# A change to a kernel

A Trainium2 kernel in Tile. Each change is traced through the code before it is run; then its result is given, and at the end why.

## The inputs

From the reference program:

~~~python
kernel_name = 'mk_prb_d4_jaxref_r8_2ae51d'
~~~

The reference program's inputs, by name, type and shape:

~~~text
L0_attn_x: float32 [16, 256, 128]
L0_attn_log_A: float32 [128, 64]
L0_attn_B_param: float32 [128, 64]
L0_attn_C_param: float32 [128, 64]
L0_attn_D_param: float32 [128]
L0_attn_log_dt: float32 [128]
L0_attn_ln_gamma: float32 [128]
L0_attn_ln_beta: float32 [128]
L0_attn_W_out: float32 [128, 128]
L0_attn_b_out: float32 [128]
L0_ffn_ln_scale: float32 [128]
L0_ffn_ln_bias: float32 [128]
L0_ffn_gate_w: float32 [8, 128]
L0_ffn_Wg: float32 [8, 128, 256]
L0_ffn_Wu: float32 [8, 128, 256]
L0_ffn_Wd: float32 [8, 256, 128]
L0_ffn_sWg: float32 [128, 256]
L0_ffn_sWu: float32 [128, 256]
L0_ffn_sWd: float32 [256, 128]
L1_attn_Wq: float32 [128, 128]
L1_attn_Wk: float32 [128, 128]
L1_attn_Wv: float32 [128, 128]
L1_attn_Wo: float32 [128, 128]
L1_attn_bo: float32 [128]
L1_ffn_w_gate: int32 [384, 128]
L1_ffn_w_up: int32 [384, 128]
L1_ffn_w_down: int32 [128, 384]
L2_attn_Wq: float32 [128, 128]
L2_attn_bq: float32 [128]
L2_attn_Wk: float32 [128, 128]
L2_attn_bk: float32 [128]
L2_attn_Wv: float32 [128, 128]
L2_attn_bv: float32 [128]
L2_attn_Wo: float32 [128, 128]
L2_attn_bo: float32 [128]
L2_ffn_w1_w: float32 [512, 128]
L2_ffn_w1_s: float32 [512]
L2_ffn_w2_w: float32 [512, 128]
L2_ffn_w2_s: float32 [512]
L2_ffn_h1_w: float32 [512, 512]
L2_ffn_h1_s: float32 [512]
L2_ffn_h2_w: float32 [512, 512]
L2_ffn_h2_s: float32 [512]
L2_ffn_w3_w: float32 [128, 512]
L2_ffn_w3_s: float32 [128]
L3_attn_Wq: float32 [128, 128]
L3_attn_Wk: float32 [128, 128]
L3_attn_Wv: float32 [128, 128]
L3_attn_Wo: float32 [128, 128]
L3_ffn_cn_w1: float32 [128, 128]
L3_ffn_cn_b1: float32 [128]
L3_ffn_cn_w2: float32 [128, 64]
L3_ffn_cn_b2: float32 [64]
L3_ffn_cn_w3: float32 [64, 32]
L3_ffn_cn_b3: float32 [32]
L3_ffn_cn_w4: float32 [32, 1]
L3_ffn_cn_b4: float32 [1]
L3_ffn_gc_w1: float32 [128, 64]
L3_ffn_gc_b1: float32 [64]
L3_ffn_gc_w2: float32 [64, 32]
L3_ffn_gc_b2: float32 [32]
L3_ffn_gc_w3: float32 [32, 1]
L3_ffn_gc_b3: float32 [1]
L3_ffn_adaptive_range: float32 [1]
~~~

## The kernel

This version passes the check below. Parts that the changes do not touch are left out, as marked.

~~~python
from contextlib import ExitStack, contextmanager
import numpy as np
import concourse.bass as bass
import concourse.tile as tile
from concourse import mybir
from concourse._compat import with_exitstack
F32 = mybir.dt.float32
BF16 = mybir.dt.bfloat16
I32 = mybir.dt.int32
AF = mybir.ActivationFunctionType
ALU = mybir.AluOpType
AX = mybir.AxisListType
PSUM = bass.MemoryType.PSUM
DRAM = bass.MemoryType.DRAM
P = 128
B, S, D = 16, 256, 128
NBLK = 8
NT = 4
E = 8
EPS = 1e-5
ISQ = float(1.0 / np.sqrt(8.0))
NEG = -1e30
HALVES = (range(0, 4), range(4, 8))
SLOTS = 256
TILES = B * S // SLOTS + E - 1
CONST = dict(ident=128, bones=128, twist=128, hmask=2, hone=2, pick=128, after=64, before=64)
CONST0 = dict(fine=16, coarse=16, rank=8, upper=128, fills=8, lower=64, tileno=TILES, rowno=1)
PK0 = dict(log_a=64, bpar=64, cpar=64, log_dt=64, dpar=32, lns=1, lnb=1, gate=8, gamma=1, beta=1, wout=128, bout=128)
PK1 = dict(wq=256, wk=256, wv=128, wo=128)
# ... lines 30 to 36 stand in the diff
    for name, n in spec.items():
        out[name] = slice(at, at + n)
        at += n
    return out, at
@with_exitstack
def program(ctx: ExitStack, tc: tile.TileContext, x, consts, consts0, rows, pk0, w0s, w0e, pk1, pk1i, pk2, pk3, out):
    nc = tc.nc
    cp = ctx.enter_context(tc.tile_pool(name="keep", bufs=1))
    dp = ctx.enter_context(tc.tile_pool(name="dram", bufs=1, space=DRAM))
    psum = {}
    def bank(name):
        return psum["now"].tile([P, 512], F32, tag="ps", name=name)
# ... lines 49 to 51 left out
    def banks(singles, pairs):
        with ExitStack() as st:
            tag = f"{len(psum)}_{singles}"
            psum["now"] = st.enter_context(
                tc.tile_pool(name=f"ps{tag}", bufs=singles, space=PSUM, reuse_waits="tile")
            )
            if pairs:
                psum["pairs"] = st.enter_context(
                    tc.tile_pool(name=f"pp{tag}", bufs=pairs, space=PSUM, reuse_waits="tile")
                )
            psum[tag] = True
            yield
    order = mybir.DependencyInfo(mybir.DependencyClass.NoSync, mybir.DependencyReason.DATA)
    def load(pool, src, spec, name, dt=F32, eng=None, behind=None):
# ... lines 66 to 68 left out
        if behind:
            tc.add_manual_dep(d.ins, behind.ins.name, order, reason="not ahead of it")
        return {k: t[:, s] for k, s in cols.items()}
    X = [cp.tile([P, NT, D], F32, tag=f"x{i}", name=f"x{i}") for i in range(NBLK)]
    xv = x.rearrange("(i n p) d -> i p n d", p=P, n=NT)
    ov = out.rearrange("(i n p) d -> i p n d", p=P, n=NT)
    xin = [nc.sync.dma_start(out=X[0], in_=xv[0])]
    early = ctx.enter_context(ExitStack())
    wp = early.enter_context(tc.tile_pool(name="l0w", bufs=1))
    W0 = load(wp, pk0, PK0, "pk0", eng=nc.scalar)
    W0.update(load(wp, consts0, CONST0, "consts0", eng=nc.scalar))
    C = load(cp, consts, CONST, "consts", eng=nc.scalar)
    for i in range(1, NBLK):
        xin.append(nc.sync.dma_start(out=X[i], in_=xv[i]))
    row = cp.tile([P, 2, D], F32, tag="row", name="row")
    ident = C["ident"]
# ... lines 85 to 87 left out
    xT = [cp.tile([P, 512], F32, tag=f"xT{i}", name=f"xT{i}") for i in range(NBLK)]
    def mm(o, l, r, start=True, stop=True):
        nc.tensor.matmul(o, l, r, start=start, stop=stop)
    def inv_std(pool, mv, n, name):
        v = pool.tile([P, n], F32, tag="rvar", name=f"v_{name}")
        r = pool.tile([P, n], F32, tag="rstd", name=name)
        nc.gpsimd.tensor_tensor(v, mv[:, :, 1], power[:, 0:n], ALU.add)
        nc.gpsimd.tensor_tensor(r, v, power[:, 16 : 16 + n], ALU.pow)
        return r
# ... lines 97 to 101 left out
        for _ in range(3):
# ... lines 103 to 106 left out
    def stats(pool, src, mv, name):
        st = pool.tile([P, NT, 6], F32, tag="bst", name=name)
        for t in range(NT):
            nc.vector.bn_stats(st[:, t, :], src[:, t, :])
            nc.vector.bn_aggr(mv[:, t, :], st[:, t, :])
    def normalise(dst, src, mv, r, at):
        for t in range(NT):
            nc.vector.tensor_scalar(
                dst[:, t, :], src[:, t, :], mv[:, at + t, 0:1], r[:, at + t : at + t + 1],
                ALU.subtract, ALU.mult,
            )
    def transpose4(src, name):
        ps = bank(name)
        for t in range(NT):
            nc.tensor.transpose(ps[:, t * P : (t + 1) * P], src[:, t, :], ident)
        return ps
    negm = []
    for n in range(2):
        t = cp.tile([P, 4, 2, 4, 2, 16], F32, tag=f"negm{n}", name=f"negm{n}")
        nc.gpsimd.memset(t, 0.0)
        negm.append(t)
    vals = []
    for n in range(2):
        t = cp.tile([P, 8, 8, 2, 16], F32, tag=f"vals{n}", name=f"vals{n}")
        nc.gpsimd.memset(t, 0.0)
        for j in range(2):
            nc.gpsimd.memset(t[64 * j : 64 * j + 64, :, :, j, 8:9], 1.0)
        vals.append(t)
    pick, after, before = (cp.tile([P, n], BF16, tag=k, name=k) for k, n in (("pick", 128), ("after", 64), ("before", 64)))
    def norm_steps(pool, blocks, layer, into=None):
        n = len(blocks) * NT
# ... lines 138 to 145 stand in the diff
            yield
            ps = transpose4(t, f"xnT{layer}_{i}")
            nc.scalar.copy(xT[i], ps)
            yield
    with early, banks(8, 0), tc.tile_pool(name="l0", bufs=2) as sp:
        shared = wp.tile([P, 6, 128], F32, tag="shared", name="shared")
        nc.sync.dma_start(out=shared.rearrange("p a b -> p (a b)"), in_=w0s)
        nc.sync.dma_start(out=row, in_=rows)
        W1 = load(cp, pk1, PK1, "pk1", eng=nc.sync)
        ones2 = wp.tile([P, P], F32, tag="ones2", name="ones2")
        nc.vector.memset(ones2, 1.0)
        sync = mybir.DependencyInfo(mybir.DependencyClass.Sync, mybir.DependencyReason.DATA)
        Z = wp.tile([P, 3, B, D], F32, tag="Z", name="Z")
# ... lines 159 to 161 left out
        for hf in range(2):
            XS.append(dp.tile([TILES * SLOTS, D], F32, tag=f"XS{hf}", name=f"XS{hf}"))
            YS.append(dp.tile([TILES * SLOTS, D], F32, tag=f"YS{hf}", name=f"YS{hf}"))
            flat = XS[hf].rearrange("(p n) d -> p n d", p=P)
            n = TILES * SLOTS // P
            fills.append([(flat[:, k : min(k + B, n), :], zero[:, 0 : min(B, n - k), :]) for k in range(0, n, B)])
        HN = NBLK // 2 * NT
        N = NBLK * NT
        scatters = [[], []]
        xn = [wp.tile([P, NT, D], F32, tag=f"xn{i}", name=f"xn{i}") for i in range(NBLK)]
        small = lambda name, hf, *shape: sp.tile([P, *shape], F32, tag=name, name=f"{name}_{hf}")
        V = nc.vector
        mvs, lgs = {}, {}
        def clear(hf):
            for o, i in fills[hf]:
                zeroed[hf].append(nc.sync.dma_start(out=o, in_=i))
        def spread(hf, ns):
            if hf not in mvs:
                mvs[hf] = small("mv0", hf, HN, 2)
            for n in ns:
                stats(sp, X[HALVES[hf][n]], mvs[hf][:, n * NT : (n + 1) * NT, :], f"st0_{hf}{n}")
        def scales(hf):
            mv = mvs[hf]
            v = small("rv0", hf, 2, HN)
            V.tensor_scalar(v[:, 0], mv[:, :, 1], EPS, None, ALU.add)
# ... lines 187 to 197 left out
        def plain(hf, n, by_act):
            i = HALVES[hf][n]
            mv, r, _, off, _, _ = mvs[hf]
# ... lines 201 to 234 left out
        slots = cp.tile([P, 2, 2, HN], I32, tag="slots", name="slots")
        top = [cp.tile([P, N], F32, tag=f"m{k}", name=f"m{k}") for k in range(2)]
        rows_of = wp.tile([P, 2, TILES], I32, tag="rows", name="rows")
        def route(hf):
# ... lines 239 to 241 left out
            wide = lambda a: a.unsqueeze(2).to_broadcast([P, HN, E])
# ... lines 243 to 295 left out
            base = full("base")
# ... lines 297 to 318 left out
        def scatter(hf, n, k):
# ... lines 320 to 325 left out
            for z in zeroed[hf]:
                tc.add_manual_dep(d.ins, z.ins.name, sync, reason="zeros before slots")
# ... lines 328 to 427 left out
        def again(i):
            return wp.tile([P, NT, D], F32, tag=f"xn{i}", name=f"xn1_{i}")
        def shared_expert(i):
# ... lines 431 to 441 left out
            xf = X[i].rearrange("p t d -> p (t d)")
            nc.vector.tensor_tensor(xf, xf, py, ALU.add)
        jobs = [(hf, j) for hf in range(2) for j in range(TILES)]
        live, experts = {}, {}
# ... lines 446 to 468 left out
        def turn_slots(k):
# ... lines 470 to 473 left out
            v["xT"] = sp.tile([P, SLOTS], F32, tag="xsT", name=f"xsT{k}", bufs=3)
# ... lines 475 to 509 left out
        def mixed(i):
            po = bank(f"po0_{i}")
            for t in range(NT):
                mm(po[:, t * P : (t + 1) * P], yT[:, t % 2, 2 * i + t // 2, :], mix, t == 0, t == NT - 1)
            xf = X[i].rearrange("p t d -> p (t d)")
# ... lines 515 to 522 left out
        with tc.manual_schedule(engines=ordered):
# ... lines 524 to 569 left out
        with tc.manual_schedule(engines=ordered):
# ... lines 571 to 589 left out
        with tc.manual_schedule(engines=ordered):
# ... lines 591 to 605 left out
        with tc.manual_schedule(engines=ordered | {mybir.EngineType.Pool}):
# ... lines 607 to 613 left out
            for k in range(NJ):
# ... lines 615 to 629 left out
                if 0 <= n < 12:
                    combine(0, n)
                    if n == 7:
                        norms.append(norm_steps(sp, (0, 1), 1, again))
                    if n == 11:
                        norms.append(norm_steps(sp, (2,), 1, again))
                if norms and next(norms[0], True):
                    norms.pop(0)
            for f in norms:
                for _ in f:
                    pass
        for k, t in (("pick", pick), ("after", after), ("before", before)):
            nc.vector.tensor_copy(t, C[k])
        left = [(0, n) for n in range(12, HN)] + [(1, n) for n in range(HN)]
        for hn in left[:6]:
            fetch_outputs(*hn)
        def rest():
            waiting = left[6:]
            for k in range(0, len(left), 2):
                for hn in left[k : k + 2]:
                    combine(*hn)
                    if waiting:
                        fetch_outputs(*waiting.pop(0))
                yield
                done = left[k + 1]
                if done[1] % NT == NT - 1:
                    yield from norm_steps(fp, (HALVES[done[0]][done[1] // NT],), 1)
    lp = ctx.enter_context(tc.tile_pool(name="late", bufs=1))
    W3 = load(lp, pk3, PK3, "pk3", eng=nc.sync, behind=stored)
    fp = ctx.enter_context(tc.tile_pool(name="work", bufs=2))
    until2 = ctx.enter_context(ExitStack())
    W2 = load(until2.enter_context(tc.tile_pool(name="late2", bufs=1)), pk2, PK2, "pk2", eng=nc.sync, behind=stored)
    def norm_half(blocks, layer, keep=None):
        mv = fp.tile([P, 4 * NT, 2], F32, tag="mv", name=f"mv{layer}_{blocks[0]}")
        for n, i in enumerate(blocks):
            stats(fp, X[i], mv[:, n * NT : (n + 1) * NT, :], f"st{layer}_{i}")
        r = inv_std(fp, mv, 4 * NT, f"r{layer}_{blocks[0]}")
        made = {}
        for n, i in enumerate(blocks):
            t = (keep or fp).tile([P, NT, D], F32, tag=f"xn{i}" if keep else "xn", name=f"xn{layer}_{i}")
            made[i] = t
            normalise(t, X[i], mv, r, n * NT)
# ... lines 672 to 678 stand in the diff
        def project(i):
            name = f"{layer}_{i}"
            t = blk[i] = dict(cx=ap_.tile([P, NT, D], F32, tag="cx", name=f"cx_{name}", bufs=3))
            for k in ("Qp", "Kp"):
                t[k] = ap_.tile([P, 2, 512], F32, tag=k, name=f"{k}_{name}")
            for k in ("Qm", "Km"):
                t[k] = ap_.tile([P, 2, 8, 2, 64], F32, tag=k, name=f"{k}_{name}")
            for T in range(2):
                ps = bank(f"pq{T}_{name}")
                mm(ps, w["wq"][:, T * P : (T + 1) * P], xT[i])
                nc.scalar.copy(t["Qp"][:, T, :], ps)
                for j in range(2):
                    nc.scalar.activation(t["Qm"][:, T, :, j, :], chunks(ps), AF.Copy, scale=C["hmask"][:, j : j + 1])
                yield
            for T in range(2):
                ps = bank(f"pk{T}_{name}")
                mm(ps, w["wk"][:, T * P : (T + 1) * P], xT[i])
                nc.scalar.copy(t["Kp"][:, T, :], ps)
                for j in range(2):
                    nc.vector.tensor_scalar(
                        t["Km"][:, T, :, j, :], chunks(t["Kp"][:, T, :]), C["hmask"][:, j : j + 1],
                        C["hone"][:, j : j + 1], ALU.mult, ALU.add,
                    )
                yield
            ps = bank(f"pv_{name}")
            for c in range(8):
                for j in range(2):
                    mm(
                        ps[64 * j : 64 * j + 64, c * 64 : (c + 1) * 64],
                        xT[i][:, c * 64 : (c + 1) * 64], w["wv"][:, 64 * j : 64 * j + 64],
                    )
            for j in range(2):
                r = slice(64 * j, 64 * j + 64)
                nc.scalar.copy(vals[i % 2][r, :, :, j, 0:8], ps[r].rearrange("p (c h k) -> p c h k", c=8, h=8))
            yield
        def score(tiles, lhs, rhs, parts, wide, cut, mask):
            for T in range(2):
                for c, at, k0, k1 in parts:
                    for g in range(4):
                        r = slice(32 * g, 32 * g + 32)
                        o = T * wide + at
# ... lines 720 to 733 left out
        def maxima(i, bl, step):
# ... lines 735 to 744 left out
            wide = 128 if step == 2 else 256
# ... lines 746 to 778 left out
        def weights(i, bl, step):
# ... lines 780 to 786 left out
            wide = 128 if step == 2 else 256
            E = t["E", bl, step] = ap_.tile([P, 4, 2 * wide], F32, tag=f"E{step}", name=f"E{step}_{name}", bufs=1)
# ... lines 789 to 792 left out
            for n in range(2):
                nc.scalar.activation(E[:, 2 * n : 2 * n + 2, :], se[n][:, :, 0 : 2 * wide], AF.Exp, scale=ISQ)
                if late:
                    for _, at in parts:
                        d = E.rearrange("p g (t q) -> p g t q", t=2)[:, 2 * n : 2 * n + 2, :, at : at + 64]
                        for j in range(2):
                            r = slice(64 * j, 64 * j + 64)
                            nc.gpsimd.affine_select(
                                out=d[r], in_=d[r], pattern=[[0, 2], [0, 2], [1, 64]], compare_op=ALU.is_ge, fill=0.0,
                                base=0, channel_multiplier=-1,
                            )
        def context(i, bl):
            t, name = blk[i], f"{layer}_{i}_{bl}"
            ps = bank(f"av_{name}")
            for n, (c, step, at, wide) in enumerate(((0, 0, 0, 256), (1, 1, 64, 256), (3, 1, 0, 256), (2, 2, 0, 128))):
                nq = 256 - 64 * c
                for T in range(2):
                    for g in range(4):
                        mm(
                            ps[32 * g : 32 * g + 32, (T + 1) * S - nq : (T + 1) * S],
                            vals[i % 2][:, 4 * bl + c, 4 * T + g].rearrange("p j k -> p (j k)"),
                            t["E", bl, step][:, g, T * wide + at : T * wide + at + nq], n == 0 and T == 0, n == 3 and T == 1,
                        )
            cu = t["cu", bl] = ap_.tile([P, 2, S], F32, tag="cu", name=f"cu_{name}")
            nc.scalar.copy(cu, ps.rearrange("p (t q) -> p t q", t=2))
        def divide(i, bl):
            t, name = blk[i], f"{layer}_{i}_{bl}"
            ps = bank(f"cu_{name}")
            for c in range(2):
                for T in range(2):
                    nc.tensor.transpose(
                        ps[:, (2 * c + T) * P : (2 * c + T + 1) * P], t["cu", bl][:, T, c * P : (c + 1) * P], ident
                    )
            p3 = ps.rearrange("p (h k) -> p h k", k=16)
            rd = ap_.tile([P, 32, 1], F32, tag="rd", name=f"rd_{name}")
            nc.vector.reciprocal(rd, p3[:, :, 8:9])
            nc.vector.tensor_tensor(
                t["cx"][:, 2 * bl : 2 * bl + 2, :].rearrange("p c (h k) -> p (c h) k", k=8), p3[:, :, 0:8],
                rd.to_broadcast([P, 32, 8]), ALU.mult,
            )
        def turn(i):
            name = f"{layer}_{i}"
            ps = transpose4(blk[i]["cx"], f"cxT_{name}")
            cT[i] = kp_.tile([P, 512], F32, tag="cT", name=f"cT_{name}", bufs=keep)
            nc.scalar.copy(cT[i], ps)
        seqs = [(i, bl) for i in blocks for bl in range(2)]
# ... lines 839 to 844 stand in the diff
                now, last, old = (seqs[k] if 0 <= k < len(seqs) else None for k in (s, s - 1, s - 2))
                if now and now[1] == 0 and now[0] != blocks[-1]:
                    coming = project(blocks[blocks.index(now[0]) + 1])
                for step in range(3):
                    if now:
# ... lines 850 to 855 stand in the diff
                        if turns:
                            turn(turns.pop())
                    elif step > 0:
                        next(coming, None)
                    if dense:
                        dense(s, 2 * step, cT)
                    if last:
                        weights(*last, step)
                    if old and step == (1 if late else 0):
                        divide(*old)
                        if old[1] == 1:
                            turns.append(old[0])
                    if step == 0:
                        next(coming, None)
                    if dense:
                        dense(s, 2 * step + 1, cT)
                if now:
                    shift(*now)
                if s < 3:
                    next(beside, None)
                if dense:
                    dense(s, 6, cT)
            for i in turns:
                turn(i)
            if dense:
                dense(len(seqs) + 2, 6, cT)
        return cT
    with tc.tile_pool(name="l1w", bufs=1) as wp:
        I1 = load(wp, pk1i, PK1I, "pk1i", dt=I32)
# ... lines 885 to 890 left out
        def gate(i, c):
            ps = bank(f"g1_{i}_{c}")
            mm(ps, F1["gate"][:, c * P : (c + 1) * P], xT[i])
            t = hs[i, c] = wp.tile([P, 512], F32, tag="h", name=f"h1_{i}_{c}", bufs=4)
            nc.scalar.activation(t, ps, AF.Tanh, scale=0.5)
            hs[i, c] = (t, ps)
        def up(i, c):
            t, g = hs[i, c]
            nc.vector.scalar_tensor_tensor(t, t, 1.0, g, ALU.add, ALU.mult)
            ps = bank(f"u1_{i}_{c}")
            mm(ps, F1["up"][:, c * P : (c + 1) * P], xT[i])
            nc.vector.tensor_tensor(t, t, ps, ALU.mult)
            hs[i, c] = t
        def down(i, cT):
            po = bank(f"po1_{i}")
            for t in range(NT):
                ot, ts_ = po[:, t * P : (t + 1) * P], slice(t * P, (t + 1) * P)
                for c in range(3):
                    mm(ot, hs[i, c][:, ts_], F1["down"][:, c * P : (c + 1) * P], c == 0, False)
                mm(ot, cT[i][:, ts_], W1["wo"], False, True)
            xf = X[i].rearrange("p t d -> p (t d)")
            nc.vector.tensor_tensor(xf, xf, po, ALU.add)
            nc.vector.tensor_tensor(X[i], X[i], row[:, 0].unsqueeze(1).to_broadcast([P, NT, D]), ALU.add)
        def dense(s, gap, cT):
            i, odd = s // 2 - 1, s % 2
            if s == 2 and gap == 0:
                whole()
            if 0 <= i < NBLK and (gap, odd) in ((2, 0), (2, 1)):
                gate(i, odd)
            if 0 <= i < NBLK and (gap, odd) in ((3, 0), (3, 1)):
                up(i, odd)
                if odd:
                    gate(i, 2)
            if 0 <= i < NBLK and (gap, odd) == (6, 1):
                up(i, 2)
            if (gap, odd) == (6, 0) and i >= 1:
# ... lines 927 to 939 stand in the diff
            w3, W2["w3"].rearrange("p (c o) -> p c o", c=4), W2["s3"].unsqueeze(1).to_broadcast([P, 4, 128]), ALU.mult
        )
        def window(i):
            qkv = []
            for n in ("q", "k", "v"):
                ps = bank(f"p{n}2_{i}")
                mm(ps, W2["w" + n], xT[i])
                t = sp.tile([P, 2, S], F32, tag=n + "2", name=f"{n}2_{i}")
                nc.scalar.activation(t.rearrange("p b s -> p (b s)"), ps, AF.Identity, bias=W2["b" + n])
                qkv.append(t)
            yield
            q, k, v = qkv
            sc = []
            for j in range(3):
                pr = sp.tile([P, 2, S], F32, tag="pr2", name=f"pr2_{i}_{j}", bufs=3)
                nc.gpsimd.tensor_tensor(pr[:, :, j:], q[:, :, j:], k[:, :, 0 : S - j], ALU.mult)
                ps = bank(f"s2_{i}_{j}").rearrange("p (b s) -> p b s", b=2)
                for b in range(2):
                    mm(ps[:, b, j:], C["bones"], pr[:, b, j:])
                sc.append(ps)
            m = sp.tile([P, 2, S], F32, tag="m2", name=f"m2_{i}")
# ... lines 961 to 963 left out
            den = sp.tile([P, 2, S], F32, tag="den2", name=f"den2_{i}")
            y = sp.tile([P, 2, S], F32, tag="y2", name=f"y2_{i}")
            for j in range(3):
                e = den if j == 0 else sp.tile([P, 2, S], F32, tag="e2", name=f"e2_{i}_{j}")
                nc.vector.tensor_tensor(e[:, :, j:], sc[j][:, :, j:], m[:, :, j:], ALU.subtract)
                nc.scalar.activation(e[:, :, j:], e[:, :, j:], AF.Exp, scale=ISQ)
                if j == 0:
                    nc.gpsimd.tensor_tensor(y, e, v, ALU.mult)
                else:
                    ev = sp.tile([P, 2, S], F32, tag="ev2", name=f"ev2_{i}_{j}")
                    nc.gpsimd.tensor_tensor(ev[:, :, j:], e[:, :, j:], v[:, :, 0 : S - j], ALU.mult)
                    nc.vector.tensor_tensor(y[:, :, j:], y[:, :, j:], ev[:, :, j:], ALU.add)
                    nc.vector.tensor_tensor(den[:, :, j:], den[:, :, j:], e[:, :, j:], ALU.add)
            nc.vector.reciprocal(den, den)
# ... lines 978 to 992 stand in the diff
                    mm(pb, W2["w2"][:, c * P : (c + 1) * P], xT[i])
                    nc.scalar.activation(h0[:, c, :], pa, AF.Silu, scale=W2["s1"][:, c : c + 1])
                    nc.vector.scalar_tensor_tensor(
                        h0[:, c, :], pb, W2["s2"][:, c : c + 1], h0[:, c, :], ALU.mult, ALU.mult
                    )
                yT = next(steps)
                prev = h0
# ... lines 1000 to 1011 stand in the diff
                nc.vector.tensor_tensor(X[i], X[i], row[:, 1].unsqueeze(1).to_broadcast([P, NT, D]), ALU.add)
                for t in range(NT):
                    ot, ts_ = po[:, t * P : (t + 1) * P], slice(t * P, (t + 1) * P)
                    mm(ot, yT[:, ts_], W2["wo"], True, False)
                    for c in range(4):
                        mm(ot, prev[:, c, ts_], w3[:, c, :], False, c == 3)
# ... lines 1018 to 1211 stand in the diff
    for name, a in parts.items():
        a = np.asarray(a)
        out[: a.shape[0], cols[name]] = a
    return out
def constants():
    i = np.arange(P)
    twist = np.zeros((P, P), np.float32)
    for to, of, sign in ((0, 64, 1), (32, 96, -1), (64, 0, -1), (96, 32, 1)):
        twist[of + np.arange(32), to + np.arange(32)] = sign
    slot, odd = i % 16, (i // 16) % 2
    own = odd[:, None] == np.arange(2)[None, :]
    return pack(CONST, dict(
        ident=np.eye(P),
        bones=(i[:, None] // 8 == i[None, :] // 8),
        twist=twist,
# ... lines 1227 to 1229 left out
        after=np.where(np.arange(64)[None, :] > (i % 64)[:, None], NEG, 0.0),
        before=np.where(np.arange(64)[None, :] < (i % 64)[:, None], NEG, 0.0),
    )), pack(CONST0, dict(
        fine=np.broadcast_to(15 - np.arange(16), (P, 16)),
        coarse=np.broadcast_to(240 - 16 * np.arange(16), (P, 16)),
        rank=np.broadcast_to(8 - np.arange(8), (P, 8)),
        upper=i[:, None] < i[None, :],
        fills=np.broadcast_to(SLOTS * np.arange(8), (P, 8)),
        lower=np.broadcast_to((np.arange(E)[None, :] < np.arange(E)[:, None]).reshape(1, -1), (P, E * E)),
        tileno=np.broadcast_to(np.arange(TILES), (P, TILES)),
        rowno=i[:, None],
    ))
def per_partition(v, rows=P):
    return np.asarray(v).reshape(-1, rows).T
def across(v, n=P):
    v = np.asarray(v).reshape(1, -1)
    return np.broadcast_to(v, (n, v.shape[1]))
def chunked(w):
    w = np.asarray(w)
    return w.reshape(-1, P, w.shape[1]).transpose(1, 0, 2).reshape(P, -1)
def paired(w):
    return np.asarray(w).reshape(P, 8, 2, 8).transpose(0, 2, 1, 3).reshape(P, 128)
def states(a):
    return np.asarray(a).reshape(2, 64, 64).transpose(0, 2, 1).reshape(P, 64)
def direct(d):
    out = np.zeros((4, 32, 2, 16), np.float32)
    out[:, 15] = np.asarray(d).reshape(2, 16, 4).transpose(2, 0, 1)
    return out.reshape(P, 32)
def headed(w):
# ... lines 1259 to 1269 stand in the diff
    a1 = {k[8:]: a for k, a in v.items() if k.startswith("L1_attn_")}
    f1 = {k[7:]: a for k, a in v.items() if k.startswith("L1_ffn_")}
    a2 = {k[8:]: a for k, a in v.items() if k.startswith("L2_attn_")}
    f2 = {k[7:]: a for k, a in v.items() if k.startswith("L2_ffn_")}
    a3 = {k[8:]: a for k, a in v.items() if k.startswith("L3_attn_")}
    f3 = {k[7:]: a for k, a in v.items() if k.startswith("L3_ffn_")}
    ex = np.zeros((P, E + 1, 6, 128), np.float32)
    for e in range(E + 1):
        g, u, d = (f0["sWg"], f0["sWu"], f0["sWd"]) if e == 0 else (f0["Wg"][e - 1], f0["Wu"][e - 1], f0["Wd"][e - 1])
        ex[:, e, 0:2] = np.asarray(g).reshape(P, 2, 128)
        ex[:, e, 2:4] = np.asarray(u).reshape(P, 2, 128)
        ex[:, e, 4:6] = np.asarray(d).reshape(2, P, 128).transpose(1, 0, 2)
    rows = np.stack([across(b) for b in (a1["bo"], a2["bo"])], 1)
    col = lambda b: np.asarray(b).reshape(-1, 1)
    consts, consts0 = constants()
    return {
        "x": np.asarray(a0["x"]).reshape(B * S, D),
# ... lines 1287 to 1289 left out
        "pk0": pack(PK0, dict(
            log_a=states(a0["log_A"]), bpar=states(a0["B_param"]), cpar=states(a0["C_param"]),
            log_dt=states(np.broadcast_to(col(a0["log_dt"]), (P, 64))), dpar=direct(a0["D_param"]), lns=col(f0["ln_scale"]), lnb=col(f0["ln_bias"]), gate=np.asarray(f0["gate_w"]).T,
            gamma=col(a0["ln_gamma"]), beta=col(a0["ln_beta"]), wout=np.asarray(a0["W_out"]).T,
            bout=across(a0["b_out"]),
        )),
        "w0s": ex[:, 0].reshape(P, -1),
        "w0e": ex[:, 1:].transpose(1, 0, 2, 3).reshape(E * P, -1),
        "pk1": pack(PK1, dict(wq=headed(a1["Wq"]), wk=headed(a1["Wk"]), wv=paired(a1["Wv"]), wo=a1["Wo"])),
        "pk1i": pack(PK1I, dict(
            gate=np.asarray(f1["w_gate"]).T, up=np.asarray(f1["w_up"]).T, down=chunked(np.asarray(f1["w_down"]).T),
        ), np.int32),
        "pk2": pack(PK2, dict(
            wq=np.asarray(a2["Wq"]).T, wk=np.asarray(a2["Wk"]).T, wv=np.asarray(a2["Wv"]).T, wo=np.asarray(a2["Wo"]).T,
            bq=col(a2["bq"]), bk=col(a2["bk"]), bv=col(a2["bv"]),
            s1=per_partition(f2["w1_s"]), s2=per_partition(f2["w2_s"]), t1=per_partition(f2["h1_s"]),
            t2=per_partition(f2["h2_s"]), s3=across(f2["w3_s"]),
            w1=np.asarray(f2["w1_w"]).T, w2=np.asarray(f2["w2_w"]).T,
            h1=chunked(np.asarray(f2["h1_w"]).T), h2=chunked(np.asarray(f2["h2_w"]).T), w3=chunked(np.asarray(f2["w3_w"]).T),
        )),
        "pk3": pack(PK3, dict(
# ... lines 1311 to 1317 stand in the diff
        )),
    }
def kernel(**inputs):
    import concourse.bacc as bacc
    from concourse.bass_utils import run_bass_kernel_spmd
    nc = bacc.Bacc("TRN2", target_bir_lowering=False, num_devices=1)
    arrays, args = {}, []
    for name, a in layout(inputs).items():
        a = np.ascontiguousarray(a)
        arrays[f"in_{name}"] = a
        args.append(nc.dram_tensor(f"in_{name}", a.shape, mybir.dt.from_np(a.dtype), kind="ExternalInput").ap())
    args.append(nc.dram_tensor("out_0", (B * S, D), F32, kind="ExternalOutput").ap())
# ... lines 1330 to 1332 left out
    return r.results[0]["out_0"].reshape(B, S, D)
~~~

## The check

Each version is built for the chip and then run in the instruction-level simulator with its race detector on. The run must end, and the outputs must be finite and agree with the reference within bounds. A version can fail by a data race, a semaphore race, a deadlock, NaN or inf, wrong values, a read of memory that it has not written, or a refusal by the build. The simulator fills memory that was never written with NaN and refuses most reads of bytes that still belong to an earlier tile. Tile gives a tile its slot at its first write; tiles of one tag take their slots in the order in which the code first writes them, while other ready work may be reordered; a deadlock over slots is found when the kernel is built.

## Change 1, to the kernel above

~~~diff
--- before.py
+++ after.py
@@ -30,7 +30,7 @@
 PK1I = dict(gate=384, up=384, down=384)
 PK2 = dict(wq=128, wk=128, wv=128, wo=128, bq=1, bk=1, bv=1, s1=4, s2=4, t1=4, t2=4, s3=128,
            w1=512, w2=512, h1=2048, h2=2048, w3=512)
-PK3 = dict(wq=256, wk=256, wv=128, wo=128, c1=128, c2=64, c3=32, c4=128, cd=4, g1=64, g2=32, g3=128,
+PK3 = dict(wq=256, wk=256, wv=128, wo=128, c1=128, c2=64, c3=32, c4=128, g1=64, g2=32, g3=128,
            cb1=1, cb2=1, cb3=1, cb4=1, gb1=1, gb2=1, gb3=1, ar=1)
 def columns(spec):
     at, out = 0, {}
@@ -138,8 +138,9 @@
         mv = pool.tile([P, n, 2], F32, tag="mvs", name=f"mv{layer}_{blocks[0]}")
         for k, i in enumerate(blocks):
             stats(pool, X[i], mv[:, k * NT : (k + 1) * NT, :], f"st{layer}_{i}")
-            yield
-        r = inv_std(pool, mv, n, f"r{layer}_{blocks[0]}")
+            if i == blocks[-1]:
+                r = inv_std(pool, mv, n, f"r{layer}_{blocks[0]}")
+            yield
         for k, i in enumerate(blocks):
             t = into(i) if into else pool.tile([P, NT, D], F32, tag="xn", name=f"xn{layer}_{i}")
             normalise(t, X[i], mv, r, k * NT)
@@ -672,7 +673,7 @@
             ps = transpose4(t, f"xnT{layer}_{i}")
             nc.scalar.copy(xT[i], ps)
         return made
-    def attention(ap_, kp_, blocks, w, layer, beside=iter(()), dense=None, keep=NBLK):
+    def attention(ap_, kp_, blocks, w, layer, beside=iter(()), dense=None, keep=2, early=()):
         cT, blk = {}, {}
         chunks = lambda a: a.rearrange("p (c k) -> p c k", c=8)
         halves = lambda a: a.rearrange("p (t c) -> p t c", t=2)
@@ -839,6 +840,8 @@
         with tc.manual_schedule(engines={mybir.EngineType.PE, mybir.EngineType.Activation, mybir.EngineType.DVE}):
             for _ in project(blocks[0]):
                 pass
+            for _ in early:
+                pass
             coming = iter(())
             turns = []
             for s in range(len(seqs) + 2):
@@ -850,6 +853,8 @@
                         maxima(*now, step)
                     if step < 2:
                         next(beside, None)
+                    if dense and step == 0:
+                        dense(s, -1, cT)
                     if step == 0 and old:
                         context(*old)
                     if step == 2 and s % 2 == 0:
@@ -927,13 +932,84 @@
                 down(i - 1, cT)
         with banks(2, 3), tc.tile_pool(name="l1a", bufs=2) as sp:
             attention(sp, wp, range(NBLK), W1, 1, rest(), dense, 2)
-    xn3p = ctx.enter_context(tc.tile_pool(name="l3n", bufs=1, side="right"))
-    xn3 = {}
-    def kept(i):
-        t = xn3[i] = (xn3p if i in HALVES[0] else fp).tile(
-            [P, NT, D], F32, tag=f"xn{i}" if i in HALVES[0] else "xn", name=f"xn3_{i}"
-        )
-        return t
+    np_ = ctx.enter_context(tc.tile_pool(name="net", bufs=1, side="right"))
+    hb4, hg3, c2, ar2 = (np_.tile([P, 1], F32, tag=k, name=k) for k in ("hb4", "hg3", "c2", "ar2"))
+    for t, k, f in ((hb4, "cb4", 0.5), (hg3, "gb3", 0.5), (c2, "ar", 0.3), (ar2, "ar", 2.0)):
+        nc.vector.tensor_scalar(t, W3[k], f, None, ALU.mult)
+    coupled = {}
+    def coupling(p, keep):
+        two = (2 * p, 2 * p + 1)
+        base = np_.tile([P, 4], F32, tag=f"base{p}", name=f"base{p}")
+        gx = np_.tile([P, 4], F32, tag="gx", name=f"gx{p}")
+        for cyc in range(3):
+            x = xT if cyc == 0 else coupled
+            h1 = []
+            for i in two:
+                ps = bank(f"c1_{i}_{cyc}")
+                mm(ps, W3["c1"], x[i])
+                h1.append(np_.tile([P, 512], F32, tag="c1", name=f"c1_{i}_{cyc}", bufs=2))
+                nc.scalar.activation(h1[-1], ps, AF.Gelu, bias=W3["cb1"])
+            if cyc == 0:
+                for n, i in enumerate(two):
+                    nc.vector.tensor_reduce(
+                        gx[:, 2 * n : 2 * n + 2], xT[i].rearrange("p (b s) -> p b s", b=2), AX.X, ALU.add
+                    )
+                nc.vector.tensor_scalar(gx, gx, 1.0 / S, None, ALU.mult)
+            yield
+            ps = bank(f"c2_{p}_{cyc}")
+            for n in range(2):
+                mm(ps[64 * n : 64 * n + 64], W3["c2"], h1[n])
+            h2 = np_.tile([P, 512], F32, tag="c2", name=f"c2_{p}_{cyc}")
+            nc.scalar.activation(h2, ps, AF.Gelu, bias=W3["cb2"])
+            if cyc == 0:
+                ps = bank(f"gc1_{p}")
+                mm(ps[0:64, 0:4], W3["g1"], gx)
+                g1 = np_.tile([64, 4], F32, tag="g1", name=f"g1_{p}")
+                nc.scalar.activation(g1, ps[0:64, 0:4], AF.Gelu, bias=W3["gb1"][0:64])
+            yield
+            ps = bank(f"c3_{p}_{cyc}")
+            for n in range(2):
+                r = slice(64 * n, 64 * n + 64)
+                mm(ps[32 * n : 32 * n + 32], W3["c3"][r], h2[r])
+            h3 = np_.tile([64, 512], F32, tag="c3", name=f"c3_{p}_{cyc}")
+            nc.scalar.activation(h3, ps[0:64], AF.Gelu, bias=W3["cb3"][0:64])
+            if cyc == 0:
+                ps = bank(f"gc2_{p}")
+                mm(ps[0:32, 0:4], W3["g2"][0:64], g1)
+                g2 = np_.tile([32, 4], F32, tag="g2", name=f"g2_{p}")
+                nc.scalar.activation(g2, ps[0:32, 0:4], AF.Gelu, bias=W3["gb2"][0:32])
+            yield
+            cs = []
+            for n, i in enumerate(two):
+                r = slice(32 * n, 32 * n + 32)
+                ps = bank(f"c4_{i}_{cyc}")
+                mm(ps, W3["c4"][r], h3[r])
+                c = np_.tile([P, 2, S], F32, tag="c4", name=f"c4_{i}_{cyc}", bufs=2)
+                nc.scalar.activation(c.rearrange("p b s -> p (b s)"), ps, AF.Tanh, bias=hb4, scale=0.5)
+                cs.append(c)
+            if cyc == 0:
+                ps = bank(f"gc3_{p}")
+                mm(ps[:, 0:4], W3["g3"][0:32], g2)
+                nc.scalar.activation(base, ps[:, 0:4], AF.Tanh, bias=hg3, scale=0.5)
+                nc.vector.tensor_scalar(base, base, 0.35, 0.35 + 0.15 - 0.5, ALU.mult, ALU.add)
+                nc.vector.tensor_scalar(base, base, ar2, 0.1, ALU.mult, ALU.add)
+            yield
+            for n, i in enumerate(two):
+                c = cs[n]
+                ps = bank(f"tw_{i}_{cyc}")
+                mm(ps, C["twist"], x[i])
+                for b in range(2):
+                    k = 2 * n + b
+                    nc.vector.tensor_scalar(c[:, b], c[:, b], c2, base[:, k : k + 1], ALU.mult, ALU.add)
+                c = c.rearrange("p b s -> p (b s)")
+                nc.vector.tensor_tensor(c, c, ps, ALU.mult)
+                if cyc == 0:
+                    y = keep.tile([P, 512], F32, tag=f"y{i}", name=f"y{i}")
+                else:
+                    y = coupled[i]
+                nc.vector.tensor_tensor(y, x[i], c, ALU.add)
+                coupled[i] = y
+            yield
     with banks(8, 0), tc.tile_pool(name="l2w", bufs=1) as wp, tc.tile_pool(name="l2", bufs=2) as sp:
         w3 = wp.tile([P, 4, 128], F32, tag="w3s", name="w3s")
         nc.vector.tensor_tensor(
@@ -978,15 +1054,17 @@
             yT = sp.tile([P, 512], F32, tag="yT2", name=f"yT2_{i}")
             nc.vector.tensor_tensor(yT, y.rearrange("p b s -> p (b s)"), den.rearrange("p b s -> p (b s)"), ALU.mult)
             yield yT
-        ahead = iter(())
+        ahead, net = iter(()), iter(())
         for blocks in HALVES:
             norm_half(blocks, 2)
             for i in blocks:
                 if i > 0:
-                    ahead = norm_steps(fp, (i - 1,), 3, kept)
+                    ahead = norm_steps(fp, (i - 1,), 3)
+                if i in (3, 5, 7):
+                    net = coupling((i - 3) // 2, np_)
                 steps = window(i)
                 next(steps)
-                h0 = sp.tile([P, 4, 512], F32, tag="h0", name=f"h0_{i}")
+                h0 = sp.tile([P, 4, 512], F32, tag="hid", name=f"h0_{i}", bufs=4)
                 for c in range(4):
                     pa, pb = bank(f"a2_{i}_{c}"), bank(f"b2_{i}_{c}")
                     mm(pa, W2["w1"][:, c * P : (c + 1) * P], xT[i])
@@ -1000,12 +1078,14 @@
                 for wn, sn in (("h1", "t1"), ("h2", "t2")):
                     for _ in range(2):
                         next(ahead, None)
-                    hn = sp.tile([P, 4, 512], F32, tag=wn, name=f"{wn}_{i}")
+                    hn = sp.tile([P, 4, 512], F32, tag="hid", name=f"{wn}_{i}", bufs=4)
                     wv = W2[wn].rearrange("p (c o) -> p c o", c=4)
                     for c in range(4):
                         ps = bank(f"{wn}_{i}_{c}")
                         for kc in range(4):
                             mm(ps, wv[:, kc, c * P : (c + 1) * P], prev[:, kc, :], kc == 0, kc == 3)
+                            if kc == 3 or kc == 1 and i == NBLK - 1:
+                                next(net, None)
                         nc.scalar.activation(hn[:, c, :], ps, AF.Gelu, scale=W2[sn][:, c : c + 1])
                     prev = hn
                 po = bank(f"po2_{i}")
@@ -1018,194 +1098,26 @@
                 xf = X[i].rearrange("p t d -> p (t d)")
                 nc.vector.tensor_tensor(xf, xf, po, ALU.add)
     until2.close()
-    with tc.tile_pool(name="l3w", bufs=1) as wp:
-        hb4 = wp.tile([P, 1], F32, tag="hb4", name="hb4")
-        nc.vector.tensor_scalar(hb4, W3["cb4"], 0.5, None, ALU.mult)
-        hg3 = wp.tile([P, 1], F32, tag="hg3", name="hg3")
-        nc.vector.tensor_scalar(hg3, W3["gb3"], 0.5, None, ALU.mult)
-        c2 = wp.tile([P, 1], F32, tag="c2", name="c2")
-        nc.vector.tensor_scalar(c2, W3["ar"], 0.3, None, ALU.mult)
-        ar2 = wp.tile([P, 1], F32, tag="ar2", name="ar2")
-        nc.vector.tensor_scalar(ar2, W3["ar"], 2.0, None, ALU.mult)
-        with banks(2, 3), tc.tile_pool(name="l3a", bufs=2) as sp:
-            gx = wp.tile([P, B], F32, tag="gx", name="gx")
-            def means():
-                yield from norm_steps(fp, (NBLK - 1,), 3, kept)
-                for i in range(NBLK):
-                    nc.vector.tensor_reduce(
-                        gx[:, 2 * i : 2 * i + 2], xT[i].rearrange("p (b s) -> p b s", b=2), AX.X, ALU.add
-                    )
-                    yield
-                nc.vector.tensor_scalar(gx, gx, 1.0 / S, None, ALU.mult)
-                yield
-            cTs = attention(sp, wp, range(NBLK), W3, 3, means())
-        with banks(4, 0), tc.tile_pool(name="l3t", bufs=4, space=PSUM, reuse_waits="tile") as tp, \
-                tc.tile_pool(name="l3", bufs=2, reuse_waits="tile") as sp:
-            base = wp.tile([P, B], F32, tag="base", name="base")
-            def context_net():
-                ps = bank("gc1")
-                mm(ps[0:64, 0:B], W3["g1"], gx)
-                g1 = sp.tile([64, B], F32, tag="g1", name="g1")
-                nc.scalar.activation(g1, ps[0:64, 0:B], AF.Gelu, bias=W3["gb1"][0:64])
-                ps = bank("gc2")
-                mm(ps[0:32, 0:B], W3["g2"][0:64], g1)
-                g2 = sp.tile([32, B], F32, tag="g2", name="g2")
-                nc.scalar.activation(g2, ps[0:32, 0:B], AF.Gelu, bias=W3["gb2"][0:32])
-                ps = bank("gc3")
-                mm(ps[:, 0:B], W3["g3"][0:32], g2)
-                nc.scalar.activation(base, ps[:, 0:B], AF.Tanh, bias=hg3, scale=0.5)
-                nc.vector.tensor_scalar(base, base, 0.35, 0.35 + 0.15 - 0.5, ALU.mult, ALU.add)
-                nc.vector.tensor_scalar(base, base, ar2, 0.1, ALU.mult, ALU.add)
-            h1, h2, h3, tws, olds = {}, {}, {}, {}, {}
-            turn = [None, None]
-            def first(hf, cyc, ns):
-                for n in ns:
-                    i = HALVES[hf][n]
-                    ps = bank(f"c1_{i}_{cyc}")
-                    mm(ps, W3["c1"], xT[i])
-                    h1[i] = sp.tile([P, 512], F32, tag="c1", name=f"c1_{i}_{cyc}", bufs=8)
-                    nc.scalar.activation(h1[i], ps, AF.Gelu, bias=W3["cb1"])
-            def second(hf, cyc):
-                for p in range(2):
-                    ps = bank(f"c2_{hf}{p}_{cyc}")
-                    for n in range(2):
-                        mm(ps[64 * n : 64 * n + 64], W3["c2"], h1[HALVES[hf][2 * p + n]])
-                    h2[hf, p] = sp.tile([P, 512], F32, tag="c2", name=f"c2_{hf}{p}_{cyc}", bufs=4)
-                    nc.scalar.activation(h2[hf, p], ps, AF.Gelu, bias=W3["cb2"])
-            def third(hf, cyc):
-                ps = bank(f"c3_{hf}_{cyc}")
-                for n in range(4):
-                    r = slice(64 * (n % 2), 64 * (n % 2) + 64)
-                    mm(ps[32 * n : 32 * n + 32], W3["c3"][r], h2[hf, n // 2][r])
-                h3[hf] = sp.tile([P, 512], F32, tag="c3", name=f"c3_{hf}_{cyc}", bufs=3)
-                nc.scalar.activation(h3[hf], ps, AF.Gelu, bias=W3["cb3"])
-            def columns_of(hf, cyc):
-                ps = bank(f"cd_{hf}_{cyc}")
-                for t in range(NT):
-                    mm(ps[:, 4 * t : 4 * t + 4], h3[hf][:, t * P : (t + 1) * P], W3["cd"])
-                c = sp.tile([P, 2, 2, 4], F32, tag="cc", name=f"cc_{hf}_{cyc}", bufs=4)
-                nc.scalar.activation(c.rearrange("p b t n -> p (b t n)"), ps[:, 0:16], AF.Tanh, bias=hb4, scale=0.5)
-                of = base[:, 8 * hf : 8 * hf + 8].rearrange("p (n b) -> p b n", b=2)
-                V = nc.vector
-                for b in range(2):
-                    V.scalar_tensor_tensor(
-                        c[:, b], c[:, b], c2, of[:, b].unsqueeze(1).to_broadcast([P, 2, 4]), ALU.mult, ALU.add
-                    )
-                if cyc == 0 or hf == 1:
-                    turn[hf] = (None, c)
-                    return
-                a, b = (sp.tile([P, 2, 2, 4], F32, tag=k, name=f"{k}_{hf}_{cyc}", bufs=4) for k in "ab")
-                pa, pb = turn[hf]
-                V.tensor_tensor(a, pb, c, ALU.mult)
-                if pa is None:
-                    V.tensor_scalar(a, a, -1.0, 1.0, ALU.mult, ALU.add)
-                    V.tensor_tensor(b, pb, c, ALU.add)
-                else:
-                    V.tensor_tensor(a, pa, a, ALU.subtract)
-                    V.tensor_tensor(b, pa, c, ALU.mult)
-                    V.tensor_tensor(b, b, pb, ALU.add)
-                turn[hf] = (a, b)
-            def twists(hf, cyc):
-                for n, i in enumerate(HALVES[hf]):
-                    ps = tws[i] = tp.tile([P, 512], F32, tag="tw", name=f"tw_{i}_{cyc}")
-                    mm(ps, C["twist"], xT[i])
-                    for b in range(2):
-                        v = slice(b * S, (b + 1) * S)
-                        nc.vector.scalar_tensor_tensor(
-                            xT[i][:, v], ps[:, v], base[:, 2 * i + b : 2 * i + b + 1], xT[i][:, v], ALU.mult, ALU.add
-                        )
-            def fourth(hf, cyc):
-                for n, i in enumerate(HALVES[hf]):
-                    r = slice(32 * n, 32 * n + 32)
-                    ps = bank(f"c4_{i}_{cyc}")
-                    mm(ps, W3["c4"][r], h3[hf][r])
-                    c = sp.tile([P, 512], F32, tag="c4", name=f"c4_{i}_{cyc}", bufs=4)
-                    nc.scalar.activation(c, ps, AF.Tanh, bias=hb4, scale=0.5)
-                    nc.vector.scalar_tensor_tensor(c, c, c2, tws[i], ALU.mult, ALU.mult)
-                    (nc.gpsimd, nc.vector)[n % 2].tensor_tensor(xT[i], xT[i], c, ALU.add)
-            def attended(hf):
-                for i in HALVES[hf]:
-                    po = tp.tile([P, 512], F32, tag="tw", name=f"po3_{i}")
-                    for t in range(NT):
-                        ts_ = slice(t * P, (t + 1) * P)
-                        mm(po[:, ts_], cTs[i][:, ts_], W3["wo"], True, hf == 0)
-                        if hf == 1:
-                            mm(po[:, ts_], xT[i][:, ts_], ident, False, True)
-                    xf = X[i].rearrange("p t d -> p (t d)")
-                    nc.vector.tensor_tensor(xf, xf, po, ALU.add)
-            col = lambda v, n: v.rearrange("p b t n -> p (b t) n")[:, :, n]
-            def finish_first():
-                a, b = turn[0]
-                nb = sp.tile([P, 2, 2, 4], F32, tag="nb", name="nb")
-                nc.vector.tensor_scalar(nb, b, -1.0, None, ALU.mult)
-                for n, i in enumerate(HALVES[0]):
-                    x, y = X[i], xn3[i]
-                    wide = lambda v, k: col(v, n).unsqueeze(2).to_broadcast([P, NT, k])
-                    quarter = lambda v, k: v[:, :, 32 * k : 32 * k + 32]
-                    m = sp.tile([P, NT, D], F32, tag="m", name=f"m_{i}", bufs=4)
-                    for k, of, v in ((0, 2, b), (1, 3, nb), (2, 0, nb), (3, 1, b)):
-                        nc.gpsimd.tensor_tensor(quarter(m, k), quarter(y, of), wide(v, 32), ALU.mult)
-                    nc.gpsimd.tensor_tensor(y, y, wide(a, D), ALU.mult)
-                    nc.vector.tensor_tensor(x, x, y, ALU.add)
-                    nc.vector.tensor_tensor(x, x, m, ALU.add)
-                    nc.sync.dma_start(out=ov[i], in_=x)
-            last = {}
-            def turn_second():
-                for i in HALVES[1]:
-                    ps = last[i] = tp.tile([P, 512], F32, tag="tw", name=f"tx3_{i}")
-                    for t in range(NT):
-                        mm(ps[:, t * P : (t + 1) * P], xT[i][:, t * P : (t + 1) * P], C["twist"])
-            def finish_second():
-                for n, i in enumerate(HALVES[1]):
-                    x = X[i]
-                    for t in range(NT):
-                        nc.vector.scalar_tensor_tensor(
-                            x[:, t], last[i][:, t * P : (t + 1) * P], col(turn[1][1], n)[:, t : t + 1], x[:, t],
-                            ALU.mult, ALU.add,
-                        )
-                    nc.sync.dma_start(out=ov[i], in_=x)
-            engines = {mybir.EngineType.PE, mybir.EngineType.Activation, mybir.EngineType.DVE, mybir.EngineType.Pool}
-            with tc.manual_schedule(engines=engines):
-                first(0, 0, range(0, 2))
-                context_net()
-                first(0, 0, range(2, 4))
-                attended(0)
-                second(0, 0)
-                twists(0, 0)
-                first(1, 0, range(0, 2))
-                third(0, 0)
-                first(1, 0, range(2, 4))
-                fourth(0, 0)
-                second(1, 0)
-                columns_of(0, 0)
-                twists(1, 0)
-                for cyc in (1, 2):
-                    first(0, cyc, range(0, 2))
-                    third(1, cyc - 1)
-                    first(0, cyc, range(2, 4))
-                    fourth(1, cyc - 1)
-                    second(0, cyc)
-                    columns_of(1, cyc - 1)
-                    if cyc == 1:
-                        twists(0, cyc)
-                    else:
-                        attended(1)
-                    first(1, cyc, range(0, 2))
-                    third(0, cyc)
-                    first(1, cyc, range(2, 4))
-                    if cyc == 1:
-                        fourth(0, cyc)
-                        second(1, cyc)
-                        columns_of(0, cyc)
-                        twists(1, cyc)
-                    else:
-                        columns_of(0, cyc)
-                        second(1, cyc)
-                        finish_first()
-                turn_second()
-                third(1, 2)
-                columns_of(1, 2)
-                finish_second()
+    with banks(2, 3), tc.tile_pool(name="l3w", bufs=1) as wp, tc.tile_pool(name="l3a", bufs=2) as sp:
+        net = coupling(NBLK // 2 - 1, wp)
+        def output(i, cT):
+            po = bank(f"po3_{i}")
+            for t in range(NT):
+                ts_ = slice(t * P, (t + 1) * P)
+                mm(po[:, ts_], cT[i][:, ts_], W3["wo"], True, False)
+                mm(po[:, ts_], coupled[i][:, ts_], ident, False, True)
+            xf = X[i].rearrange("p t d -> p (t d)")
+            nc.vector.tensor_tensor(xf, xf, po, ALU.add)
+            nc.sync.dma_start(out=ov[i], in_=X[i])
+        def between(s, gap, cT):
+            if s == 0:
+                for _ in range(2):
+                    next(net, None)
+            if gap == 2 and s % 2 == 1 and s >= 5:
+                output((s - 5) // 2, cT)
+            if s == 2 * NBLK + 2:
+                output(NBLK - 1, cT)
+        attention(sp, wp, range(NBLK), W3, 3, dense=between, early=norm_steps(fp, (NBLK - 1,), 3))
 def pack(spec, parts, dtype=np.float32):
     cols, n = columns(spec)
     out = np.zeros((P, n), dtype)
@@ -1259,11 +1171,6 @@
     out = np.zeros((P, 16, 16), np.float32)
     out[:, :, 0:8] = np.asarray(w).reshape(P, 16, 8)
     return out.reshape(P, 256)
-def apart(w):
-    out = np.zeros((4, 32, 4), np.float32)
-    for j in range(4):
-        out[j, :, j] = np.asarray(w).reshape(32)
-    return out.reshape(P, 4)
 def layout(v):
     a0 = {k[8:]: a for k, a in v.items() if k.startswith("L0_attn_")}
     f0 = {k[7:]: a for k, a in v.items() if k.startswith("L0_ffn_")}
@@ -1311,7 +1218,7 @@
             wq=headed(np.asarray(a3["Wq"]).T), wk=headed(np.asarray(a3["Wk"]).T), wv=paired(np.asarray(a3["Wv"]).T),
             wo=np.asarray(a3["Wo"]).T,
             c1=f3["cn_w1"], c2=f3["cn_w2"], c3=np.tile(np.asarray(f3["cn_w3"]), (2, 1)),
-            c4=np.tile(np.broadcast_to(np.asarray(f3["cn_w4"]), (32, P)), (4, 1)), cd=apart(f3["cn_w4"]),
+            c4=np.tile(np.broadcast_to(np.asarray(f3["cn_w4"]), (32, P)), (4, 1)),
             g1=f3["gc_w1"], g2=f3["gc_w2"], g3=np.broadcast_to(np.asarray(f3["gc_w3"]), (32, P)),
             cb1=col(f3["cn_b1"]), cb2=np.tile(col(f3["cn_b2"]), (2, 1)), cb3=np.tile(col(f3["cn_b3"]), (4, 1)), cb4=across(f3["cn_b4"]),
             gb1=col(f3["gc_b1"]), gb2=col(f3["gc_b2"]), gb3=across(f3["gc_b3"]), ar=across(f3["adaptive_range"]),
~~~

### Trace

**1. Hunks in order.**
- `PK3` loses `cd`; `apart` and its use in `layout` go too.
- `norm_steps`: `inv_std` moves before the last stats `yield`; tags `rvar`, `rstd`.
- `attention`: default `keep=2` (tag `cT`), new `early` generator, new call `dense(s, -1, cT)` at step 0.
- `l3n`, `kept` and `xn3` removed. New pool `net` (bufs=1) with `hb4`, `hg3`, `c2`, `ar2` and generator `coupling` (tags `base{p}`, `gx`, `c1`, `c2`, `g1`, `c3`, `g2`, `c4`, `y{i}`; banks of tag `ps`).
- Layer 2 loop: `net = coupling(...)` at i = 3, 5, 7.
- `h0`, `h1`, `h2` merge into tag `hid`, bufs=4; `next(net, None)` after `kc == 3`, and after `kc == 1` for i = 7.
- Old layer 3 replaced by `coupling(3, wp)`, `output`, `between`.

**2. `norm_steps` for one block.** Next 1 runs stats and `inv_std`, next 2 normalises, next 3 transposes and copies into `xT[i]`, next 4 ends. `ahead` gets 2 nexts in each of the `h1` and `h2` passes, so `xT[i-1]` holds layer 3 values from the start of the `h2` pass of trip i. `r` is assigned before its use because the last block always matches `blocks[-1]`.

**3. How far does each `net` run?** One coupling has 5 yields × 3 cycles = 15 working nexts.
- Trips with i ≠ 7 give 2 × 4 = 8 nexts. p=0 gets 16 over i = 3, 4; p=1 gets 16 over i = 5, 6.
- At i = 7 there are 16 nexts, enough for p=2.
- p=0 reads `xT[0]`, `xT[1]`, rewritten at i = 1, 2. p=1 reads `xT[2]`, `xT[3]`, rewritten at i = 3, 4. p=2 reads `xT[4]`, `xT[5]`, rewritten at i = 5, 6.

Every read follows its layer 3 write. `norm_half` for the second half writes only `xT[4..7]`, before trip 4.

**4. p=3 and `output`.** `early` normalises block 7 before s = 0, and `xT[6]` was done at i = 7. At s = 0, `between` is called for gaps -1, 0, 1, 2, 3, 4, 5, 6: 8 calls × 2 = 16 nexts, which completes `y6`, `y7`.
- `output(0)` runs at s = 5, gap 2. `divide(0,1)` ran at s = 3 and `turn(0)` at s = 4, step 2.
- `output(6)` runs at s = 17, after `turn(6)` at s = 16.
- `turn(7)` follows the loop, and the final call has s = 18, giving `output(7)`.
- With `keep=2`, `cT[j]` is read at s = 2j+5 and `cT[j+2]` is written at s = 2j+8, so two slots suffice.

The layer 1 `dense` at gap -1 meets none of its printed conditions.

**5. Tag `hid`.** `h0`, `h1`, `h2` are live within a trip, 3 of 4 slots. The next `h0` takes the fourth, and the next `h1` takes the slot of the previous `h0`, which is dead. No cycle there.

**6. PSUM slots in layer 2.** At `kc == 1`, i = 7, the open `ps` holds one bank of 8 while a coupling step takes up to 3 more. These are other tiles, and the Trainium skill, "PSUM — Partial Sum Buffer", limits what `first_mm` clears to the bank holding the output, so the open group keeps its bits. Each coupling bank is read before its `yield`. In layer 3 the 2-slot pool serves the `c4` step's three banks in turn: the third waits on the first `Tanh`, which is issued earlier.

**7. Row tiles into one bank.** `mm(ps[32 * n : 32 * n + 32], W3["c3"][r], h2[r])` uses operand rows 0–63 and 64–127, with outputs on partitions 0–31 and 32–63. These are different quadrants, and the Trainium skill, "PSUM — Partial Sum Buffer", reports the collision for one bank × quadrant. The same page also quotes a stricter per-bank rule for row tiles, so this stays a possible B. The `c4` matmuls use separate banks.

**8. Values.** The old update added `base·tw` and then `tanh·c2·tw`. The new one forms `(tanh·c2 + base)·tw + x`, with `tw` from the same `x[i]`, which is equal. `gx` column `2n+b` matches `base[:, k]` with `k = 2 * n + b`. `cb3[0:64]` is the 32-row bias tiled, matching `h3` of 64 rows. `output` adds `cT·wo` and the final `coupled[i]` transposed through `ident`. The arithmetic closes.

**9. New names in pool `net`.** The constants are made by
`np_.tile([P, 1], F32, tag=k, name=k) for k in ("hb4", "hg3", "c2", "ar2")`,
so the scalar `c2` has tag `"c2"`. Inside `coupling`:
`h2 = np_.tile([P, 512], F32, tag="c2", name=f"c2_{p}_{cyc}")`.
This is the same pool and the same tag, with no `bufs` argument, and the pool was opened with `bufs=1`. In the old code the scalar lived in `wp` and `h2` in `sp`, so the tags never met. Do the two now need the one slot at the same time?

**10. Following tag `"c2"`.**
- The scalar is written first: `nc.vector.tensor_scalar(t, W3[k], f, None, ALU.mult)`. It takes the only slot.
- Its readers are `nc.vector.tensor_scalar(c[:, b], c[:, b], c2, base[:, k : k + 1], ...)`, 4 per cycle, 48 in all, the last at p=3, cyc=2. The slot is released only after these.
- At p=0, cyc=0 (i = 3, second next), `nc.scalar.activation(h2, ps, AF.Gelu, ...)` is the first write of `c2_0_0` and needs that slot.
- The first reader of the scalar needs `c`, written by the `Tanh` on bank `c4_0_0`. That needs `h3`, which needs the `c3` matmul reading `h2[r]`.

So `h2` waits for the release of scalar `c2`, the release waits for its readers, and the readers wait for `h2`. No reordering breaks this, since tiles of one tag take their slots in the order in which the code first writes them, and the readers' wait for `h2` is data dependence. It is a deadlock over slots, found at build.

**11. Other tags in `net`.** `gx`, `g1`, `g2`, `c3` are each read before their next tile is written. `c1` and `c4` hold two live tiles in two slots. `hb4`, `hg3`, `ar2`, `base{p}`, `y{i}` share a tag with nothing. Only `"c2"` collides.

**12. Space and operands.** `net` adds about 24 KiB per partition: `y0..y5` 12, `c1` 4, `c4` 4, `c2` 2, `c3` 2. `l3n` (8 KiB) goes, and `hid` takes 32 KiB against the former 48 KiB, so layer 2 is about level. The full total cannot be formed because allocating lines are left out. Each new VectorE instruction has at most one PSUM input, and GpSimd touches no bank.

**13. Weighing.** The slot cycle on tag `"c2"` is certain on every schedule and is met at build, before any simulation, so it ranks above the possible row-tile conflict of step 7. Values, ordering and the other slots close. The forecast is a deadlock reported by the build.

Verdict before the run: it deadlocks (chance of passing: 4 in 100).

### Result

The version deadlocked.

~~~text
DeadlockException: Deadlock detected!
Tile xn2_5_7905 (needed by I-7906, InstTensorScalarPtr from kernel.py::114) is waiting for a slot of tag 'xn' of pool 'work' (bufs=2); all of that tag's slots are held by xn2_4_7894, xn3_2_7693.
Tile c2_0_0_7726 (needed by I-7727, InstActivation from kernel.py::963) is waiting for a slot of tag 'c2' of pool 'net' (bufs=1); all of that tag's slots are held by c2_6996.
If the tiles on a line above must be live at the same time, raise bufs= for their tag or give some of them another tag.
  line 1237, in kernel: with tile.TileContext(nc) as tc:
~~~

## Trying a fix

Step 10 found it: c2_0_0_7726 waits for the one slot of tag 'c2' in pool 'net', held by scalar c2_6996. The xn2_5_7905 line likely follows from that stall. The activations h2 need their own tag; no other printed tag in the pool collides.

~~~diff
--- before.py
+++ after.py
@@ -960,5 +960,5 @@
             for n in range(2):
                 mm(ps[64 * n : 64 * n + 64], W3["c2"], h1[n])
-            h2 = np_.tile([P, 512], F32, tag="c2", name=f"c2_{p}_{cyc}")
+            h2 = np_.tile([P, 512], F32, tag="hc2", name=f"c2_{p}_{cyc}")
             nc.scalar.activation(h2, ps, AF.Gelu, bias=W3["cb2"])
             if cyc == 0:
~~~

The scalar keeps its slot to the last cycle while each h2 reuses another, free once the two c3 matmuls have read it. The cost is one small padded slot beside the 2 KiB one. The xn wait should go too, since xn3_2 is transposed before xn2_5 is written. What remains is a space total or a PSUM slot order resting on left-out lines in layer 3; both look less likely than a pass. Chance of passing: 85 in 100.

The patched version passed the check.

The run confirms the cause and the patch, and bears out that the `xn` wait went with the cycle, though that link was a reading that no run tested alone; the patched version was not run on a chip. The patch cures the fault and adds no ordering. It gives up no part of the change, only one more small slot in `net`. The other place to mend is the scalar's tag in the tuple of names.

## Why change 1 failed

The deciding rule is Tile's: tiles of one tag in one pool share its `bufs` slots, and a slot is freed only after the holder's last access. Where `tag=` is given, a Python name or a differing shape does not separate two tiles; pool and tag do.

On a chip. The build stops while the instructions are being ordered, so no program exists and nothing reaches a chip.

The trace in hindsight. Steps 9 and 10 hold and decided the case. The trace did not foresee the wait on tag `xn`; the patched version leaves that code as it was and passes. It also keeps the row-tile matmuls of step 7, so the race detector does not object to them; their behaviour on hardware was not run. It settles the space doubt of step 12, whose total rested on left-out lines, and bears out the values of step 8.

To carry over. When a change gathers tiles from several pools into one pool, list every tag in it, including tags generated from a tuple of names, and check for a tile, such as a long-lived constant, that still holds a slot for which another tile of its tag must wait, while its own later readers depend on that waiting tile.
